# A change to a kernel

A Trainium2 kernel in raw Bass. Each change is traced through the code before it is run; then its result is given, and at the end why.

## The inputs

From the reference program:

~~~python
kernel_name = 'mk_xattn_seq_d4_seqx_r4_90f5fc'
~~~

The reference program's inputs, by name, type and shape:

~~~text
x: float32 [8, 256, 512]
ctx_2048: float32 [8, 256, 512]
mask_Bx1x2048_bf1: bool [8, 1, 512]
mask_BxS2_ik0: int32 [8, 256]
mask_Bx1xSxS2_ff0: float32 [8, 1, 256, 256]
L0_xattn_Wq: float32 [256, 256]
L0_xattn_bq: float32 [256]
L0_xattn_Wk: float32 [256, 256]
L0_xattn_bk: float32 [256]
L0_xattn_Wv: float32 [256, 256]
L0_xattn_bv: float32 [256]
L1_xattn_q_w: float32 [512, 512]
L1_xattn_q_b: float32 [512]
L1_xattn_kv_w: float32 [512, 1024]
L1_xattn_kv_b: float32 [1024]
L1_xattn_out_w: float32 [512, 512]
L1_xattn_out_b: float32 [512]
L1_xattn_postnorm_w: float32 [512]
L1_xattn_mlp_w1: float32 [512, 2048]
L1_xattn_mlp_b1: float32 [2048]
L1_xattn_mlp_w2: float32 [2048, 512]
L1_xattn_mlp_b2: float32 [512]
L2_xattn_Wq: float32 [512, 512]
L2_xattn_bq: float32 [512]
L2_xattn_Wk: float32 [512, 128]
L2_xattn_bk: float32 [128]
L2_xattn_Wv: float32 [512, 128]
L2_xattn_bv: float32 [128]
L2_xattn_Wo: float32 [512, 512]
L2_xattn_bo: float32 [512]
L2_xattn_gamma: float32 [512]
L2_xattn_beta: float32 [512]
L3_xattn_Wq: float32 [256, 256]
L3_xattn_Wk: float32 [256, 256]
L3_xattn_Wv: float32 [256, 256]
L3_xattn_Wo: float32 [256, 256]
L3_xattn_ln_q_g: float32 [256]
L3_xattn_ln_q_b: float32 [256]
L3_xattn_ln_kv_g: float32 [256]
L3_xattn_ln_kv_b: float32 [256]
L3_xattn_ffn_ln_g: float32 [256]
L3_xattn_ffn_ln_b: float32 [256]
L3_xattn_W1: float32 [256, 512]
L3_xattn_b1: float32 [512]
L3_xattn_W2: float32 [512, 256]
L3_xattn_b2: float32 [256]
~~~

## The kernel

This version passes the check below. Parts that the changes do not touch are left out, as marked.

~~~python
import numpy as np
import concourse.bass as bass
from concourse import mybir
from contextlib import ExitStack
COLS = [("bq0", 2), ("bk0", 2), ("qb1", 4), ("kb1", 4), ("pn1", 4), ("mb1", 16), ("bq2", 4), ("bk2", 1),
        ("gkv3", 2), ("bkv3", 2), ("gf3", 2), ("bf3", 2), ("b13", 4), ("b23", 2)]
ROWS = [("bv0", 256), ("vb1", 512), ("ob1", 512), ("mb2", 512), ("bv2", 128), ("bo2", 512), ("g2", 512), ("be2", 512),
        ("gq3", 256), ("bq3", 256)]
B, HALVES = 8, 2
NEG = 1e30
class Engine:
    def __init__(self, sem):
        self.ops, self.sem, self.n, self.seen = [], sem, 0, {}
    def wait(self, *tokens):
        for t in tokens:
            if t is None:
                continue
            if isinstance(t, list):
                self.wait(*t)
                continue
            sem, value = t
            if self.seen.get(id(sem), 0) < value:
                self.seen[id(sem)] = value
                self.ops.append(lambda e, s=sem, v=value: e.wait_ge(s, v))
    def do(self, f, *waits):
        self.wait(*waits)
        self.n += 1
        self.ops.append(lambda e: f(e).then_inc(self.sem, 1))
        return (self.sem, self.n)
    def quiet(self, f, *waits):
        self.wait(*waits)
        self.ops.append(f)
    def last(self):
        return (self.sem, self.n) if self.n else None
# ... lines 35 to 37 left out
class Dma(Engine):
    def __init__(self, sems, engine=None):
# ... lines 40 to 43 left out
    def go(self, out, in_, *waits):
        i = self.k % len(self.sems)
        self.k += 1
        s = self.sems[i]
        if self.count[i]:
            self.wait((s, self.count[i]))
        self.wait(*waits)
        self.count[i] += 16
        self.ops.append(lambda e: e.dma_start(out, in_).then_inc(s, 16))
        return (s, self.count[i])
# ... lines 54 to 81 left out
def build_program(nc, I, out, batches=B):
    fp32, bf16, u8, i32 = mybir.dt.float32, mybir.dt.bfloat16, mybir.dt.uint8, mybir.dt.int32
    ALU, ACT, AX = mybir.AluOpType, mybir.ActivationFunctionType, mybir.AxisListType
    ctx = ExitStack()
    with ctx:
        sem = lambda n: ctx.enter_context(nc.semaphore(n))
        pe, act, dve, pool = Engine(sem("s_pe")), Engine(sem("s_act")), Engine(sem("s_dve")), Engine(sem("s_pool"))
        sp = Dma([sem(f"s_dma{i}") for i in range(48)])
        pq = Dma([sem(f"s_pdma{i}") for i in range(16)], pool)
        aq = Dma([sem(f"s_adma{i}") for i in range(16)], act)
        PS = ctx.enter_context(nc.psum_tensor("PS", [128, 8, 512], fp32))
# ... lines 93 to 103 left out
        sb_of = lambda c, layer="": (lambda n, shape, dt=fp32: c.enter_context(nc.sbuf_tensor(layer + n, shape, dt)))
        sbg = sb_of(ctx)
# ... lines 106 to 127 left out
        for e in (act, dve):
            e.wait(t_cols)
        pe.wait(t_id, t_ones, t_idb)
# ... lines 131 to 136 left out
        def barrier(moved=None):
            tokens = [x.last() for x in (pe, act, dve, pool)] + (transfers() if moved is None else moved)
            for x in (pe, act, dve, pool, sp):
                x.wait(*tokens)
        def load_rows(sb, names):
            r = {}
            for n in names:
# ... lines 144 to 146 left out
                dve.wait(sp.go(t[:, :], I["rows"][0:1, a:a + w].broadcast_to([128, w])))
            return r
        loaded = {}
        def load_w(sb, name, k, n, chunk=None):
            t = sb("w_" + name, [128, k, n])
            loaded[name] = []
            for c in range(0, n, chunk or n):
                x = slice(c, c + (chunk or n))
                loaded[name].append(aq.go(t[:, :, x], I[name].rearrange("(k p) n -> p k n", p=128)[:, :, x]))
            return t
        def project(bank, lo, hi, pairs, *waits):
            pe.wait(bank.free, *waits)
            for i, (l, r) in enumerate(pairs[:-1]):
                pe.quiet(lambda e, l=l, r=r, i=i: e.matmul(bank.t[:, lo:hi], l, r, start=(i == 0), stop=False,
                                                           skip_group_check=True))
# ... lines 162 to 174 stand in the diff
            return [t_F, d1, d2]
        def stack(dst, free, T, t_T, scr, parts, nt, d, cols_):
            view = scr.t[0:128 * 3 * nt * cols_].rearrange("(i n p q) -> i n p q", i=3, n=nt, p=128)
            w = sp.go(view.rearrange("i n p q -> p i n q"), T, t_T, scr.free)
            ready = []
            for rows, i in parts:
                ready.append(sp.go(rows, view[i].rearrange("n (h d) q -> d (n h) q", d=d), w, free))
            scr.free = ready
            return w, ready
        def stack_rows(free, T, t_T, scr, parts):
            view = scr.t[0:128 * 3 * 512].rearrange("(i d h q) -> i d h q", i=3, d=16, h=8)
            w = [sp.go(view[i].rearrange("d h q -> h d q"), T[:, i, :], t_T[i], scr.free) for i in range(3)]
            ready = []
            for rows, i, n, same in parts:
                src = view[i:i + 1].broadcast_to([n, 16, 8, 512]) if same else view[i:i + n].rearrange("i d h q -> (i d) h q")
# ... lines 190 to 192 left out
        def transposes(dsts, srcs, bank, *waits):
            pe.wait(bank.free, *waits)
# ... lines 195 to 197 left out
        def maxima_rows(M, t_M, nh, nqt, SP, MT, Q):
# ... lines 199 to 202 left out
            b_ = dve.do(lambda e: e.scalar_tensor_tensor(out=r[:, :, :], in0=m[:, :, :], scalar=-1.0, in1=m3[:, 0], op0=ALU.mult,
# ... lines 204 to 207 left out
            def turn():
                bank = bankA.next()
                pe.wait(bank.free, d_)
# ... lines 211 to 224 left out
        class Sums:
# ... lines 226 to 235 left out
            def put(self, d, at, src, t):
                x = sp.go(d.t[0][at[0]:at[1], at[2]:at[3]], src, t, d.free)
# ... lines 238 to 241 left out
            def fetch(self, d):
                d.s = self.small.next()
                d.fetched = sp.go(d.s.t[:, :], self.dense(d.t[0]), d.tokens, d.s.free)
            def invert(self, d):
                s = d.s
                b_ = dve.do(lambda e: e.reciprocal(s.t[:, :], s.t[:, :]), d.fetched)
                c_ = sp.go(self.dense(d.t[1]), s.t[:, :], b_)
                s.free = [c_]
                d.tokens = [c_]
# ... lines 251 to 269 stand in the diff
            pass
        tail = []
        def pipeline(items, a0, a1, a2, c, p, spans=((0.0, 0.9), (0.0, 0.8), (0.05, 0.8), (0.0, 1.0), (0.0, 1.0)),
                     keep=False, begin=nop):
            n = len(items)
            stages = (a0, a1, a2, c, p)
            first = 0 if a0 else 1
            for i in range(first, n + 4):
                lists = []
                for s, (f, span) in enumerate(zip(stages, spans)):
                    k = i - s
                    if f is None:
# ... lines 282 to 309 left out
        def attend(it, heads, nkt, w, scale, Pring, lhs, vones, spread=4, bankS=bankS):
            steps = []
            pend = []
            def scores(h):
                def f():
# ... lines 315 to 317 left out
                    for c0 in range(0, nkt, per):
                        bank = bankC.next()
                        pe.wait(bank.free, it.t_rows, it.st.ready, it.t_stack)
# ... lines 321 to 336 left out
            def values(g, kt):
                def f():
                    four = pend[4 * g:4 * g + 4]
                    if kt == 0:
                        it.bv = bankV if vones else bankVV.next()
                        pe.wait(it.bv.free)
                    bv = it.bv
                    pe.wait(*[P.ready for _, P in four], it.t_V)
                    if vones:
                        pe.wait(bankS.free if kt == 0 else None)
# ... lines 347 to 379 left out
        def layer0():
            with ExitStack() as lc:
# ... lines 382 to 388 left out
                T = Ring([Slot(sb(f"T{i}", [128, 3, 512], bf16)) for i in range(2)])
                F = Ring([Slot(sb(f"F{i}", [128, 512])[:, :]) for i in range(2)])
# ... lines 391 to 402 left out
                sm = sb("sm", [128, 16])
# ... lines 404 to 406 left out
                def a1(it):
# ... lines 408 to 411 left out
                    def load():
                        s.X, s.C, s.mk8, s.mk, s.mb = X.next(), C.next(), MK8.next(), MK.next(), MB.next()
                        s.tX = pq.go(s.X.t[:, :, :], I["x"][it.b].rearrange("(n p) t -> p n t", p=128), s.X.free)
                        s.tC = pq.go(s.C.t[:, :, :], I["ctx"][it.b].rearrange("(n p) t -> p n t", p=128), s.C.free)
                        t8 = pq.go(s.mk8.t[:, :], I["mask0"][it.b].broadcast_to([128, 512]), s.mk8.free)
                        s.tmk = dve.do(lambda e: e.tensor_copy(s.mk.t[:, :], s.mk8.t[:, :]), t8, s.mk.free)
                        s.tmb = dve.do(lambda e: e.tensor_scalar(s.mb.t[:, :], s.mk.t[0:1, :], -1.0, NEG, ALU.add, ALU.mult),
# ... lines 419 to 421 left out
                    def qk(w, wn, src, tsrc, bias, scr, parts):
                        hold = {}
                        def f():
                            bank, Tn, Fn = bankA.next(), T.next(), F.next()
# ... lines 426 to 433 stand in the diff
                            tk = split3([Tn.t[:, i, :] for i in range(3)], Fn, a)
                            wr, ready = stack_rows(it.st.free, Tn.t, tk, scr.next(), parts)
                            Tn.free = wr
                            it.t_stack += ready
                        return [f, (g, 0.04)]
                    def vproj(tp):
                        def f():
                            bank = bankA.next()
                            for k in range(2):
                                tt = 2 * tp + k
                                t = project(bank, 128 * k, 128 * k + 128,
                                            [(s.C.t[:, c, tt * 128:tt * 128 + 128], wv[:, c, it.h * 128:it.h * 128 + 128])
                                             for c in range(2)], s.tC, loaded["WvT0"])
# ... lines 447 to 450 left out
                            for k in range(2):
                                src = bank.t[:, 128 * k:128 * k + 128].rearrange("p (h d) -> p h d", d=16)
# ... lines 453 to 474 left out
                def a2(it):
                    QS, KS = it.st.t
                    steps = []
                    tk = []
                    def smax(h, qt):
                        def f():
                            bank = bankA.next()
                            t = pe.do(lambda e: e.matmul(bank.t[:, :], QS[0:97, h, qt * 128:qt * 128 + 128], KS[0:97, h, :],
                                                         start=True, stop=True), bank.free, it.t_stack, it.st.ready)
                            d = dve.do(lambda e: e.tensor_reduce(it.m.t[:, qt, h:h + 1], bank.t[:, :], AX.X, ALU.max), t, it.m.free)
                            bank.free = [d]
                            tk.append(d)
                            it.last_s = t
# ... lines 488 to 542 left out
                    def f1(n):
                        def f():
                            a = dve.do(lambda e: e.tensor_tensor_reduce(
                                out=Xt[:, n, :], in0=Xt[:, n, :], in1=mk[:, :], scale=1.0, scalar=0.0, op0=ALU.mult,
                                op1=ALU.add, accum_out=sm[:, n:n + 1]), s.tX, s.tmk, dve.last(), act.last(), pool.last(), s.xread)
                            b_ = act.do(lambda e: e.activation(o[:, n, :], Xt[:, n, :], ACT.Square,
                                                               accum_out=sm[:, 2 + n:3 + n]), a, OUT.free, act.last())
                            s.d = [b_] if n == 0 else s.d + [b_]
                            if n == 1:
                                s.n = dve.do(lambda e: e.tensor_reduce(sm[:, 4:5], mk[:, :], AX.X, ALU.add))
                        return f
                    def f2():
                        t = dve.do(lambda e: e.reciprocal(sm[:, 5:6], sm[:, 4:5]), s.n)
                        t = dve.do(lambda e: e.tensor_scalar(sm[:, 6:10], sm[:, 0:4], sm[:, 5:6], None, ALU.mult), t, s.d)
                        t1 = dve.do(lambda e: e.tensor_tensor(sm[:, 10:12], sm[:, 6:8], sm[:, 6:8], ALU.mult), t)
                        t2 = dve.do(lambda e: e.tensor_tensor(sm[:, 12:14], sm[:, 8:10], sm[:, 10:12], ALU.subtract), t1)
                        s.t3 = dve.do(lambda e: e.tensor_scalar(sm[:, 12:14], sm[:, 12:14], 0.0, 1e-5, ALU.max, ALU.add), t2)
                    def f3(n):
                        def f():
                            if n == 0:
                                s.te, s.tm, s.t4, s.rf = {}, {}, {}, []
                            m, x, y = me[:, n, :], ex[:, n, :], o[:, n, :]
                            s.tm[n] = dve.do(lambda e: e.tensor_tensor(m, m, RB.t[:, n, :], ALU.mult), s.t_me, s.t_rb)
                            t2 = pool.do(lambda e: e.tensor_tensor(x, x, RB.t[:, n, :], ALU.mult), s.t_me, s.t_rb)
                            s.rf += [s.tm[n], t2]
                            if n == 1:
                                RB.free = s.rf
                            t = dve.do(lambda e: e.tensor_tensor(y, m, m, ALU.mult), s.tm[n], s.d)
                            s.te[n] = [t, t2]
                        return f
                    def f3b(n):
                        def f():
                            x, y = ex[:, n, :], o[:, n, :]
                            t = dve.do(lambda e: e.tensor_tensor(x, x, y, ALU.subtract), s.te[n])
                            s.te[n] = dve.do(lambda e: e.tensor_scalar(x, x, 0.0, None, ALU.max), t)
                            if n == 1:
                                s.t4 = act.do(lambda e: e.activation(ex[:, :, :], ex[:, :, :], ACT.Sqrt), list(s.te.values()))
                                s.t5 = act.do(lambda e: e.activation(sm[:, 14:16], sm[:, 12:14], ACT.Sqrt), s.t3)
# ... lines 581 to 595 left out
                        def f():
                            x = Xt[:, n, :]
                            q = pool if n else dve
                            a = q.do(lambda e: e.tensor_tensor(x, x, me[:, n, :], ALU.add), s.last[n], s.tm[n])
                            s.last[n] = q.do(lambda e: e.tensor_tensor(o[:, n, :], x, mk[:, :], ALU.mult), a)
                            if n == 0:
                                last = list(s.last.values())
                                s.X.free = s.mk.free = s.me.free = last
                                OUT.free = [sp.go(x1[it.b].rearrange("(n p) t -> p n t", p=128), o[:, :, :], last)]
# ... lines 605 to 614 left out
        def layer1a():
            with ExitStack() as lc:
# ... lines 617 to 633 left out
                F = Ring([Slot(sb(f"F{i}", [128, 512])) for i in range(2)])
# ... lines 635 to 643 left out
                sm = sb("sm", [128, 4])
# ... lines 645 to 650 left out
                def a1(it):
# ... lines 652 to 656 left out
                    def load():
# ... lines 658 to 669 left out
                        def f():
                            bank = bankA.next()
                            t = transposes([bank.t[:, q * 128:q * 128 + 128] for q in range(4)],
                                           [s.L.t[:, tt, q * 128:q * 128 + 128] for q in range(4)], bank, s.tL)
                            a = act.do(lambda e: e.activation(s.H.t[:, :, 256 + tt * 128:384 + tt * 128],
                                                              bank.t[:, :].rearrange("p (a b) -> p a b", a=4), ACT.Copy),
                                       t, s.H.free)
                            bank.free = [a]
                            s.tH.append(a)
                        return f
                    def qk(w, wn, bias, dsts, T, scr, nc_, lo):
                        hold = {"tk": []}
                        def f(o):
                            og = 2 * it.h + o
                            if o == 0:
                                hold["T"] = T.next()
                                for x in (act, dve, pool):
                                    x.wait(hold["T"].free)
                            Tn = hold["T"]
                            bank, Fn = bankA.next(), F.next()
                            t = project(bank, 0, nc_, [(w[:, c, og * 128:og * 128 + 128], s.H.t[:, c, lo:lo + nc_])
# ... lines 691 to 698 stand in the diff
                            Tn, (Fn, Fv, a) = hold["T"], hold[o]
                            hold["tk"].append(split3([Tn.t[:, i, o, :] for i in range(3)], Fv, a))
                            Fn.free = Fv.free
                            if o == 1:
                                wr, ready = stack(None, it.st.free, Tn.t[:, :, :, :], hold["tk"], scr.next(),
                                                  [(d[32 * r:32 * r + 32, :, :], i) for d, order in dsts for r, i in enumerate(order)],
                                                  2, 32, nc_)
                                Tn.free = [wr]
# ... lines 707 to 709 left out
                        def f():
                            bank = bankA.next()
                            t = project(bank, 0, 256, [(s.H.t[:, c, tt * 128:tt * 128 + 128],
                                                        wv[:, c, it.h * 256:it.h * 256 + 256]) for c in range(4)], s.tH, loaded["v_w1"])
                            d = dve.do(lambda e: e.tensor_tensor(it.vv.t[:, tt, :], bank.t[:, 0:256],
                                                                 rows["vb1"][:, it.h * 256:it.h * 256 + 256], ALU.add),
                                       t, it.vv.free)
                            bank.free = [d]
                            it.t_V.append(d)
                            s.H.free = [t]
# ... lines 720 to 731 left out
                def a2(it):
                    QA, QB, KA, KB = it.st.t
                    tk = []
                    def smax(h, qt):
                        def f():
                            bank = bankA.next()
                            t = pe.do(lambda e: e.matmul(bank.t[:, :], QA[0:97, h, qt * 128:qt * 128 + 128], KA[0:97, h, :],
                                                         start=True, stop=True), bank.free, it.t_stack, it.st.ready)
                            d = dve.do(lambda e: e.tensor_reduce(it.m.t[:, qt, h:h + 1], bank.t[:, :], AX.X, ALU.max), t, it.m.free)
                            bank.free = [d]
                            tk.append(d)
# ... lines 743 to 768 left out
                def p(it):
                    s = it.s
                    def fet():
                        sums.fetch(it.sums)
                    def inv():
                        sums.invert(it.sums)
                    def spread():
# ... lines 776 to 784 left out
                    def f0():
# ... lines 786 to 788 left out
                    def f1():
                        s.sq, s.banks = [], []
                        L, j = s.L.t, s.at.t.rearrange("p (a b) q -> p a (b q)", a=2)
# ... lines 792 to 796 left out
                        for tt, (bank, t1) in enumerate(s.banks):
                            a = dve.do(lambda e, tt=tt, bank=bank: e.tensor_tensor(L[:, tt, :], bank.t[:, :], L[:, tt, :],
                                                                                 ALU.add), t1)
                            bank.free = [a]
                            b_ = dve.do(lambda e, tt=tt: e.tensor_tensor(L[:, tt, :], L[:, tt, :], rows["ob1"][:, :], ALU.add), a)
# ... lines 802 to 814 stand in the diff
                sb = sb_of(lc, "l1b_")
                rows = load_rows(sb, ["mb2"])
                w1 = load_w(sb, "mlp_w1", 4, 2048, 256)
# ... lines 818 to 823 left out
                for b in range(0, batches, 2):
# ... lines 825 to 827 left out
                    ty = sp.go(yn.t[:, 0:n4, :], y1[b:b + nb].rearrange("b (n p) t -> p (b n) t", p=128), yn.free)
# ... lines 829 to 840 left out
                    for o in range(16):
# ... lines 842 to 844 left out
                        a = act.do(lambda e, o=o, bank=bank: e.activation(H1.t[:, o, 0:w], bank.t[:, 0:w], ACT.Gelu_apprx_tanh,
                                                                          bias=col["mb1"][:, o:o + 1]), t, H1.free)
# ... lines 847 to 849 left out
                    last = []
# ... lines 851 to 865 left out
        def layer2():
            with ExitStack() as lc:
# ... lines 868 to 876 left out
                T = Ring([Slot(sb(f"T{i}", [128, 3, 2, 256], bf16)) for i in range(2)])
                F = Ring([Slot(sb(f"F{i}", [128, 256])[:, :]) for i in range(2)])
# ... lines 879 to 892 left out
                st_ = sb("st", [128, 2, 6])
                mv = sb("mv", [128, 2, 2])
                rs = sb("rs", [128, 2])
# ... lines 896 to 901 left out
                def a0(it):
                    s = it.s
                    def load():
# ... lines 905 to 915 left out
                        def f():
                            bank = bankA.next()
                            t = transposes([bank.t[:, q * 128:q * 128 + 128] for q in range(4)],
                                           [s.X.t[:, tt, q * 128:q * 128 + 128] for q in range(4)], bank, s.tX)
                            a = act.do(lambda e: e.activation(s.XT.t[:, :, tt * 128:tt * 128 + 128],
                                                              bank.t[:, :].rearrange("p (a b) -> p a b", a=4), ACT.Copy),
                                       t, s.XT.free)
                            bank.free = [a]
                            s.tXT = [a] if tt == 0 else s.tXT + [a]
                        return f
                    return [] if it.h else [load, nop, nop, nop, xt(0), xt(1), masks]
                def a1(it):
# ... lines 928 to 932 left out
                    if it.h == 0:
                        s.ks, s.vv = KSR.next(), VV.next()
                        s.t_k, s.t_V = [], []
# ... lines 936 to 943 stand in the diff
                        def f(o):
                            og = 2 * it.h + o
                            if o == 0:
                                hold["T"] = T.next()
                                for x in (act, dve, pool):
                                    x.wait(hold["T"].free)
                            t, *hold[o] = project3(wq, "Wq2", og * 128, s.XT.t, s.tXT, col["bq2"][:, og:og + 1], hold["T"], o)
# ... lines 951 to 957 stand in the diff
                                                  [(Q[16 * r:16 * r + 16, :, :], i) for r, i in enumerate([0, 1, 2, 0, 1, 0])],
                                                  2, 16, 256)
                                Tn.free = [wr]
                                it.t_stack += ready + s.t_k
                        return [lambda: f(0), (lambda: g(0), 0.04), lambda: f(1), (lambda: g(1), 0.04)]
                    def k():
                        hold = {}
                        def f():
                            Tn = T.next()
                            for x in (act, dve, pool):
                                x.wait(Tn.free)
# ... lines 969 to 975 stand in the diff
                                              1, 16, 256)
                            Tn.free = [wr]
                            s.t_k = ready + s.ks.ready
                        return [f, (g, 0.04)]
                    def v():
                        bank = bankA.next()
                        for tt in range(2):
                            t = project(bank, 128 * tt, 128 * tt + 128,
                                        [(s.C.t[:, c, tt * 128:tt * 128 + 128], wv[:, c, :]) for c in range(4)], s.tC,
# ... lines 985 to 997 left out
                def a2(it):
                    s, Q = it.s, it.qs.t
                    tk = []
                    def smax(hp, qt):
                        def f():
                            bank = bankA.next()
                            pe.wait(bank.free, it.t_stack, it.qs.ready)
# ... lines 1005 to 1028 left out
                def c(it):
                    s, Q = it.s, it.qs.t
                    pend, steps = [], []
                    def scores(kv, kt):
                        def f():
# ... lines 1034 to 1038 left out
                            add = []
# ... lines 1040 to 1051 left out
                            Pk.ready.append(act.do(lambda e: e.activation(Pk.t[:, kt, :, :], Pk.t[:, kt, :, :], ACT.Exp,
                                                                          scale=0.25), add))
                        return f
                    def values(g, kt):
                        def f():
                            two = pend[2 * g:2 * g + 2]
                            if kt == 0:
                                it.bv = bankVV.next()
                                pe.wait(it.bv.free)
                            pe.wait(*[x.ready for x in two], s.t_V)
# ... lines 1062 to 1100 left out
                def p(it):
                    s = it.s
                    def fet():
                        sums.fetch(it.sums)
                    def inv():
                        sums.invert(it.sums)
                    def spread():
# ... lines 1108 to 1117 left out
                    def f0():
# ... lines 1119 to 1121 left out
                    def f1(tt):
                        def f():
# ... lines 1124 to 1127 left out
                            a = dve.do(lambda e: e.tensor_tensor(y, bank.t[:, :], s.X.t[:, tt, :], ALU.add), t, Y.free)
                            bank.free = [a]
                            a = dve.do(lambda e: e.tensor_tensor(y, y, rows["bo2"][:, :], ALU.add), a)
                            a = dve.do(lambda e: e.bn_stats(st_[:, tt, :], y), a)
                            a = dve.do(lambda e: e.bn_aggr(mv[:, tt, :], st_[:, tt, :]), a)
                            s.a = [a] if tt == 0 else s.a + [a]
                            if tt == 1:
# ... lines 1135 to 1142 stand in the diff
                            a = dve.do(lambda e: e.tensor_scalar(y, y, mv[:, tt, 0:1], rs[:, tt:tt + 1], ALU.subtract, ALU.mult),
                                       s.t_rs)
                            a = dve.do(lambda e: e.tensor_tensor(y, y, rows["g2"][:, :], ALU.mult), a)
                            a = dve.do(lambda e: e.tensor_tensor(y, y, rows["be2"][:, :], ALU.add), a)
                            s.last = [a] if tt == 0 else s.last + [a]
# ... lines 1148 to 1154 stand in the diff
                sb = sb_of(lc, "l3_")
                rows = load_rows(sb, ["gq3", "bq3"])
                wq, wk, wv, wo = (load_w(sb, n, 2, 256) for n in ("Wq3", "Wk3", "Wv3", "Wo3"))
# ... lines 1158 to 1164 stand in the diff
                QT = Ring([Slot((sb(f"QT{i}", [128, 2, 512]), sb(f"KT{i}", [128, 2, 512]))) for i in range(2)])
                ST = Ring([Slot((sb(f"QS{i}", [128, 8, 512], bf16), sb(f"KS{i}", [128, 8, 512], bf16))) for i in range(3)])
                st_ = sb("st", [128, 8, 6])
                mv = sb("mv", [128, 8, 2])
                rs = sb("rs", [128, 8])
                T = Ring([Slot(sb(f"T{i}", [128, 3, 512], bf16)) for i in range(2)])
                F = Ring([Slot(sb(f"F{i}", [128, 512])[:, :]) for i in range(1)])
# ... lines 1172 to 1181 left out
                HTT = Slot(sb("HTT", [128, 2, 512]))
# ... lines 1183 to 1185 left out
                mv2 = sb("mv2", [128, 4, 2])
                rs2 = sb("rs2", [128, 4])
# ... lines 1188 to 1192 left out
                def a0(it):
                    s = it.s
                    def load():
                        s.X, s.qn, s.kn, s.qt = X.next(), QN.next(), KN.next(), QT.next()
                        s.tX = pq.go(s.X.t[:, :, :], x3[it.b].rearrange("(n p) t -> p n t", p=128), s.X.free)
# ... lines 1198 to 1207 stand in the diff
                            t = transposes([bank.t[:, (2 * k + cc) * 128:(2 * k + cc) * 128 + 128] for k in range(2) for cc in range(2)],
                                           [s.X.t[:, cc, (2 * tp + k) * 128:(2 * tp + k) * 128 + 128] for k in range(2) for cc in range(2)],
                                           bank, s.tX)
                            d = dve.do(lambda e: e.tensor_tensor(s.qn.t[:, 2 * tp:2 * tp + 2, :],
                                                                 bank.t[:, :].rearrange("p (a b) -> p a b", a=2),
                                                                 pos[:, 2 * tp:2 * tp + 2, :], ALU.add), t, s.qn.free)
                            bank.free = [d]
                            s.X.free = [t]
                            for k in range(2):
                                tt = 2 * tp + k
# ... lines 1218 to 1226 stand in the diff
                            a = dve.do(lambda e: e.tensor_scalar(q, q, mv[:, tt, 0:1], rs[:, tt:tt + 1], ALU.subtract, ALU.mult),
                                       s.t_rs)
                            a = dve.do(lambda e: e.tensor_tensor(q, q, rows["gq3"][:, :], ALU.mult), a)
                            s.tq.append(dve.do(lambda e: e.tensor_tensor(q, q, rows["bq3"][:, :], ALU.add), a))
                            s.tk.append(dve.do(lambda e: e.tensor_scalar(k, k, mv[:, 4 + tt, 0:1], rs[:, 4 + tt:5 + tt],
                                                                         ALU.subtract, ALU.mult), s.t_rs))
                        return f
                    def tr(cc):
                        def f():
# ... lines 1236 to 1239 left out
                            t = transposes([bank.t[:, tt * 128:tt * 128 + 128] for tt in range(4)],
                                           [s.qn.t[:, tt, cc * 128:cc * 128 + 128] for tt in range(4)], bank, s.tq)
# ... lines 1242 to 1245 left out
                            t = transposes([bank.t[:, tt * 128:tt * 128 + 128] for tt in range(4)],
                                           [s.kn.t[:, tt, cc * 128:cc * 128 + 128] for tt in range(4)], bank, s.tk)
                            a = act.do(lambda e, bank=bank: e.activation(KTt[:, cc, :], bank.t[:, :], ACT.Identity,
                                                                         bias=col["bkv3"][:, cc:cc + 1],
                                                                         scale=col["gkv3"][:, cc:cc + 1]), t, s.qt.free)
                            bank.free = [a]
# ... lines 1252 to 1258 stand in the diff
                    QS, KS = it.st.t
                    it.t_stack, it.t_V = [], []
                    steps = []
                    def qk(w, wn, k_, scr, parts):
                        hold = {}
                        def f():
                            src, ts = s.qt.t[k_], (s.t_kt if k_ else s.t_qt)
                            bank, Tn, Fn = bankA.next(), T.next(), F.next()
# ... lines 1267 to 1274 stand in the diff
                            tk = split3([Tn.t[:, i, :] for i in range(3)], Fn, a)
                            wr, ready = stack_rows(it.st.free, Tn.t, tk, scr.next(), parts)
                            Tn.free = wr
# ... lines 1278 to 1300 left out
                def a2(it):
                    QS, KS = it.st.t
                    tk = []
                    def smax(h, qt):
                        def f():
                            bank = bankA.next()
                            t = pe.do(lambda e: e.matmul(bank.t[:, :], QS[0:97, h, qt * 128:qt * 128 + 128], KS[0:97, h, :],
                                                         start=True, stop=True), bank.free, it.t_stack, it.st.ready)
                            d = dve.do(lambda e: e.tensor_reduce(it.m.t[:, qt, h:h + 1], bank.t[:, :], AX.X, ALU.max), t, it.m.free)
                            bank.free = [d]
                            tk.append(d)
# ... lines 1312 to 1345 left out
                def p(it):
                    s = it.s
                    def fet():
                        sums.fetch(it.sums)
                    def inv():
                        sums.invert(it.sums)
                    def spread():
# ... lines 1353 to 1360 left out
                    def f0():
                        s.t_at = [q.do(lambda e, n=n: e.tensor_tensor(s.nc.t[:, n, :], s.nc.t[:, n, :], RB.t[:, n, :], ALU.mult),
                                       s.t_nc, s.t_rb) for n, q in enumerate((dve, pool))]
                        RB.free = s.t_at
                    def f1(tt):
                        def f():
# ... lines 1367 to 1369 left out
                            q = s.qn.t[:, tt, :]
                            a = dve.do(lambda e: e.tensor_tensor(q, bank.t[:, 0:256], q, ALU.add), t)
                            bank.free = [a]
                            a = dve.do(lambda e: e.bn_stats(st2[:, tt, :], q), a)
                            a = dve.do(lambda e: e.bn_aggr(mv2[:, tt, :], st2[:, tt, :]), a)
                            s.a = [a] if tt == 0 else s.a + [a]
# ... lines 1376 to 1384 stand in the diff
                            s.t_rs2, HH.free))
                    def f3(cc):
                        def f():
# ... lines 1388 to 1392 left out
                            a = act.do(lambda e, bank=bank: e.activation(HTT.t[:, cc, :], bank.t[:, :], ACT.Identity,
                                                                         bias=col["bf3"][:, cc:cc + 1],
                                                                         scale=col["gf3"][:, cc:cc + 1]), t, HTT.free)
# ... lines 1396 to 1420 left out
                    def f5(cc):
                        def f():
# ... lines 1423 to 1425 left out
                            d = dve.do(lambda e: e.scalar_tensor_tensor(
                                out=RT.t[:, cc, :], in0=bank.t[:, :], scalar=col["b23"][:, cc:cc + 1], in1=RT.t[:, cc, :],
                                op0=ALU.add, op1=ALU.add), t, s.t_rt)
                            bank.free = [d]
                            s.last = [d] if cc == 0 else s.last + [d]
                            if cc == 1:
# ... lines 1432 to 1438 stand in the diff
        layer0()
        layer1a()
        layer1b()
# ... lines 1442 to 1445 left out
        def _(e):
            sp.run(e)
# ... lines 1448 to 1459 left out
def lay_out(i):
# ... lines 1461 to 1475 left out
    pos = np.zeros((512, 256), np.float32)
# ... lines 1477 to 1505 left out
~~~

## The check

Each version is built for the chip and then run in the instruction-level simulator with its race detector on. The run must end, and the outputs must be finite and agree with the reference within bounds. A version can fail by a data race, a semaphore race, a deadlock, NaN or inf, wrong values, a read of memory that it has not written, or a refusal by the build. The simulator fills memory that was never written with NaN and refuses most reads of bytes that still belong to an earlier tile.

## Change 1, to the kernel above

~~~diff
--- before.py
+++ after.py
@@ -162,13 +162,18 @@
             l, r = pairs[-1]
             return pe.do(lambda e: e.matmul(bank.t[:, lo:hi], l, r, start=(len(pairs) == 1), stop=True,
                                             skip_group_check=True))
-        def evacuate(src, t_src, T0, F, bias=None):
+        def evacuate(src, t_src, T0, F, bias=None, whole=False):
             b = 0.0 if bias is None else bias
             a0 = act.do(lambda e: e.activation(T0, src, ACT.Identity, bias=b), t_src)
-            return a0, act.do(lambda e: e.activation(F.t, src, ACT.Identity, bias=b), F.free)
-        def split3(T, F, t_F):
+            if whole:
+                return [act.do(lambda e: e.activation(F.t, src, ACT.Identity, bias=b), F.free)]
+            if bias is None:
+                return [dve.do(lambda e: e.tensor_tensor(F.t, src, T0, ALU.subtract), a0, F.free)]
+            return [dve.do(lambda e: e.scalar_tensor_tensor(out=F.t, in0=src, scalar=bias, in1=T0, op0=ALU.add,
+                                                            op1=ALU.subtract), a0, F.free)]
+        def split3(T, F, t_F, whole=False):
             f = F.t
-            d0 = dve.do(lambda e: e.tensor_tensor(f, f, T[0], ALU.subtract), t_F)
+            d0 = dve.do(lambda e: e.tensor_tensor(f, f, T[0], ALU.subtract), t_F) if whole else t_F
             d1 = dve.do(lambda e: e.tensor_copy(T[1], f), d0)
             d2 = pool.do(lambda e: e.tensor_tensor(T[2], f, T[1], ALU.subtract), d1)
             F.free = [d2]
@@ -251,19 +256,26 @@
             def spread(self, d, dst, lo, hi, rep, free):
                 x = sp.go(dst, d.t[1][lo:hi, None, :].broadcast_to([hi - lo, rep, self.w]), d.tokens, free)
                 return x
-        magic = sbg("magic", [128, 3, 8])
-        def rstd_of(ms, var, eps, scale, *waits):
+        magic_ = {n: sbg("magic_" + n, [128, 3, 8]) for n in ("in", "out")}
+        def rstd_steps(magic, ms, var, eps, scale, waits, done):
             n = ms.shape[1]
             x, y, z = (magic[:, i, 0:n] for i in range(3))
-            t = dve.do(lambda e: e.tensor_scalar(x, var, scale, eps, ALU.mult, ALU.add), *waits, dve.last())
-            t = dve.do(lambda e: e.tensor_scalar(z.bitcast(i32), x.bitcast(i32), 1, None, ALU.arith_shift_right), t)
-            t = dve.do(lambda e: e.tensor_scalar(y.bitcast(i32), z.bitcast(i32), -1.0, float(0x5f3759df), ALU.mult, ALU.add), t)
-            for k in range(3):
-                t = dve.do(lambda e: e.tensor_tensor(z, y, y, ALU.mult), t)
-                t = dve.do(lambda e: e.tensor_tensor(z, z, x, ALU.mult), t)
-                t = dve.do(lambda e: e.tensor_scalar(z, z, -0.5, 1.5, ALU.mult, ALU.add), t)
-                t = dve.do(lambda e, o=ms if k == 2 else y: e.tensor_tensor(o, y, z, ALU.mult), t)
-            return t
+            hold = {}
+            def guess():
+                t = dve.do(lambda e: e.tensor_scalar(x, var, scale, eps, ALU.mult, ALU.add), waits(), dve.last())
+                t = dve.do(lambda e: e.tensor_scalar(z.bitcast(i32), x.bitcast(i32), 1, None, ALU.arith_shift_right), t)
+                hold["t"] = dve.do(lambda e: e.tensor_scalar(y.bitcast(i32), z.bitcast(i32), -1.0, float(0x5f3759df), ALU.mult,
+                                                             ALU.add), t)
+            def newton(k):
+                def f():
+                    t = dve.do(lambda e: e.tensor_tensor(z, y, y, ALU.mult), hold["t"])
+                    t = dve.do(lambda e: e.tensor_tensor(z, z, x, ALU.mult), t)
+                    t = dve.do(lambda e: e.tensor_scalar(z, z, -0.5, 1.5, ALU.mult, ALU.add), t)
+                    hold["t"] = dve.do(lambda e, o=ms if k == 2 else y: e.tensor_tensor(o, y, z, ALU.mult), t)
+                    if k == 2:
+                        done(hold["t"])
+                return f
+            return [guess, newton(0), newton(1), newton(2)]
         class Item:
             pass
         def nop():
@@ -426,8 +438,8 @@
                             t = project(bank, 0, 512, [(w[:, c, it.h * 128:it.h * 128 + 128], src()[:, c, :]) for c in range(2)],
                                         tsrc(), loaded[wn])
                             act.wait(Tn.free)
-                            a0, a1_ = evacuate(bank.t[:, :], t, Tn.t[:, 0, :], Fn, bias[:, it.h:it.h + 1])
-                            bank.free = [a1_]
+                            a1_ = evacuate(bank.t[:, :], t, Tn.t[:, 0, :], Fn, bias[:, it.h:it.h + 1])
+                            bank.free = a1_
                             hold["x"] = (Tn, Fn, a1_)
                         def g():
                             Tn, Fn, a = hold["x"]
@@ -691,8 +703,8 @@
                                                        for c in range(4)], s.tH, loaded[wn])
                             Fv = Slot(Fn.t[:, 0:nc_])
                             Fv.free = Fn.free
-                            a0, a1_ = evacuate(bank.t[:, 0:nc_], t, Tn.t[:, 0, o, :], Fv, bias[:, og:og + 1])
-                            bank.free = [a1_]
+                            a1_ = evacuate(bank.t[:, 0:nc_], t, Tn.t[:, 0, o, :], Fv, bias[:, og:og + 1])
+                            bank.free = a1_
                             s.H.free = [t]
                             hold[o] = (Fn, Fv, a1_)
                         def g(o):
@@ -802,13 +814,16 @@
                             s.sq.append(act.do(lambda e, tt=tt: e.activation(j[:, tt, :], L[:, tt, :], ACT.Square,
                                                                              accum_out=sm[:, tt:tt + 1]), b_, t, dve.last()))
                         s.at.free = [t, s.sq[-1]]
+                    rstd = rstd_steps(magic_["out"], sm[:, 2:4], sm[:, 0:2], 1e-6, 1.0 / 512, lambda: s.sq,
+                                      lambda t: setrs(t))
+                    def setrs(t):
+                        s.t_rs = t
                     def f2():
-                        L = s.L.t
-                        t = rstd_of(sm[:, 0:2], sm[:, 0:2], 1e-6, 1.0 / 512, s.sq)
-                        last = [dve.do(lambda e, tt=tt: e.tensor_scalar(L[:, tt, :], L[:, tt, :], sm[:, tt:tt + 1],
+                        L, t = s.L.t, s.t_rs
+                        last = [dve.do(lambda e, tt=tt: e.tensor_scalar(L[:, tt, :], L[:, tt, :], sm[:, 2 + tt:3 + tt],
                                                                         None, ALU.mult), t) for tt in range(2)]
                         s.L.free = [pq.go(y1[it.b].rearrange("(n p) t -> p n t", p=128), L[:, :, :], last)]
-                    return [nop, fet, nop, nop, inv, nop, nop, nop, spread, nop, nop, nop, f0, nop, nop, nop, f1, nop, nop, f2]
+                    return [nop, fet, nop, nop, inv, nop, nop, nop, spread, nop, nop, nop, f0, nop, nop, nop, f1, nop] + rstd + [f2]
                 pipeline(items_of(), None, a1, a2, c, p, begin=begin)
         def layer1b():
             with ExitStack() as lc:
@@ -936,8 +951,8 @@
                     def project3(w, wn, o, src, ts, bias, Tn, i_):
                         bank, Fn = bankA.next(), F.next()
                         t = project(bank, 0, 256, [(w[:, c, o:o + 128], src[:, c, :]) for c in range(4)], ts, loaded[wn])
-                        a0, a1_ = evacuate(bank.t[:, 0:256], t, Tn.t[:, 0, i_, :], Fn, bias)
-                        bank.free = [a1_]
+                        a1_ = evacuate(bank.t[:, 0:256], t, Tn.t[:, 0, i_, :], Fn, bias, True)
+                        bank.free = a1_
                         return t, Fn, a1_
                     def q():
                         hold = {"tk": []}
@@ -951,7 +966,7 @@
                             s.XT.free = [t]
                         def g(o):
                             Tn, (Fn, a) = hold["T"], hold[o]
-                            hold["tk"].append(split3([Tn.t[:, i, o, :] for i in range(3)], Fn, a))
+                            hold["tk"].append(split3([Tn.t[:, i, o, :] for i in range(3)], Fn, a, True))
                             if o == 1:
                                 Q = it.qs.t
                                 wr, ready = stack(None, it.qs.free, Tn.t[:, :, :, :], hold["tk"], scrq.next(),
@@ -969,7 +984,7 @@
                             hold["x"] = (Tn, *project3(wk, "Wk2", 0, s.C.t, s.tC, col["bk2"][:, 0:1], Tn, 0)[1:])
                         def g():
                             Tn, Fn, a = hold["x"]
-                            tk = split3([Tn.t[:, i, 0, :] for i in range(3)], Fn, a)
+                            tk = split3([Tn.t[:, i, 0, :] for i in range(3)], Fn, a, True)
                             K = s.ks.t
                             wr, ready = stack(None, s.ks.free, Tn.t[:, :, 0:1, :], tk, scrk.next(),
                                               [(K[16 * r:16 * r + 16, :, :], i) for r, i in enumerate([0, 0, 0, 1, 1, 2])],
@@ -1135,8 +1150,9 @@
                                 s.at.free = [t]
                                 s.X.free = [a]
                         return f
-                    def f2():
-                        s.t_rs = rstd_of(rs[:, :], mv[:, :, 1], 1e-6, 1.0, s.a)
+                    def setrs(t):
+                        s.t_rs = t
+                    rstd = rstd_steps(magic_["out"], rs[:, :], mv[:, :, 1], 1e-6, 1.0, lambda: s.a, setrs)
                     def f3(tt):
                         def f():
                             y = Y.t[:, tt, :]
@@ -1148,7 +1164,7 @@
                             if tt == 1:
                                 Y.free = [sp.go(x3[it.b].rearrange("(n p) t -> p n t", p=128), Y.t[:, :, :], s.last)]
                         return f
-                    return [nop, nop, fet, nop, nop, inv, nop, nop, spread, nop, nop, f0, nop, nop, nop, f1(0), f1(1), nop, f2, f3(0), f3(1)]
+                    return [nop, nop, fet, nop, nop, inv, nop, nop, spread, nop, nop, f0, nop, nop, nop, f1(0), f1(1)] + rstd + [f3(0), f3(1)]
                 pipeline(items_of(), a0, a1, a2, c, p, ((0.0, 0.9), (0.0, 0.65), (0.1, 0.72), (0.0, 1.0), (0.0, 1.0)), keep=True)
         def layer3():
             with ExitStack() as lc:
@@ -1158,7 +1174,8 @@
                 w1 = load_w(sb, "W13", 2, 512)
                 w2 = load_w(sb, "W23", 4, 256)
                 pos = sb("pos", [128, 4, 256])
-                dve.wait(sp.go(pos[:, :, :], I["pos"].rearrange("(n p) c -> p n c", p=128)))
+                t_pos = sp.go(pos[:, :, :], I["pos"].rearrange("(n p) c -> p n c", p=128))
+                dve.wait(t_pos)
                 X = Ring([Slot(sb(f"X{i}", [128, 2, 512])) for i in range(1)])
                 QN = Ring([Slot(sb(f"QN{i}", [128, 4, 256])) for i in range(3)])
                 KN = Ring([Slot(sb(f"KN{i}", [128, 4, 256])) for i in range(1)])
@@ -1198,10 +1215,14 @@
                         s.tC = pq.go(s.kn.t[:, :, :], I["ctxT"][it.b].rearrange("(n p) t -> p n t", p=128), s.kn.free)
                         s.ln = []
                     def kn():
-                        a = dve.do(lambda e: e.tensor_tensor(s.kn.t[:, :, :], s.kn.t[:, :, :], pos[:, :, :], ALU.add), s.tC)
-                        for tt in range(4):
-                            b_ = dve.do(lambda e, tt=tt: e.bn_stats(st_[:, 4 + tt, :], s.kn.t[:, tt, :]), a)
-                            s.ln.append(dve.do(lambda e, tt=tt: e.bn_aggr(mv[:, 4 + tt, :], st_[:, 4 + tt, :]), b_))
+                        s.t_kn = pool.do(lambda e: e.tensor_tensor(s.kn.t[:, :, :], s.kn.t[:, :, :], pos[:, :, :], ALU.add), s.tC,
+                                         t_pos)
+                    def kst(lo):
+                        def f():
+                            for tt in range(lo, lo + 2):
+                                b_ = dve.do(lambda e, tt=tt: e.bn_stats(st_[:, 4 + tt, :], s.kn.t[:, tt, :]), s.t_kn)
+                                s.ln.append(dve.do(lambda e, tt=tt: e.bn_aggr(mv[:, 4 + tt, :], st_[:, 4 + tt, :]), b_))
+                        return f
                     def qn(tp):
                         def f():
                             bank = bankA.next()
@@ -1218,9 +1239,10 @@
                                 b_ = dve.do(lambda e, tt=tt: e.bn_stats(st_[:, tt, :], s.qn.t[:, tt, :]), d)
                                 s.ln.append(dve.do(lambda e, tt=tt: e.bn_aggr(mv[:, tt, :], st_[:, tt, :]), b_))
                         return f
-                    def rstd():
-                        s.t_rs = rstd_of(rs[:, :], mv[:, :, 1], 1e-5, 1.0, s.ln)
+                    def setrs(t):
+                        s.t_rs = t
                         s.tq, s.tk = [], []
+                    rstd = rstd_steps(magic_["in"], rs[:, :], mv[:, :, 1], 1e-5, 1.0, lambda: s.ln, setrs)
                     def norm(tt):
                         def f():
                             q, k = s.qn.t[:, tt, :], s.kn.t[:, tt, :]
@@ -1252,7 +1274,8 @@
                             s.t_kt.append(a)
                             s.kn.free = [t]
                         return f
-                    return [] if it.h else [load, nop, nop, nop, kn, qn(0), qn(1), nop, rstd, norm(0), norm(1), norm(2), norm(3), nop, tr(0), tr(1)]
+                    return [] if it.h else ([load, nop, nop, kn, nop, qn(0), qn(1), kst(0), kst(2)] + rstd
+                                             + [norm(0), norm(1), norm(2), norm(3), nop, tr(0), tr(1)])
                 def a1(it):
                     s = it.s
                     it.st, it.vv, it.m = ST.next(), VV.next(), M.next()
@@ -1267,8 +1290,8 @@
                             t = project(bank, 0, 512, [(w[:, c, it.h * 128:it.h * 128 + 128], src[:, c, :]) for c in range(2)], ts,
                                         loaded[wn])
                             act.wait(Tn.free)
-                            a0, a1_ = evacuate(bank.t[:, :], t, Tn.t[:, 0, :], Fn)
-                            bank.free = [a1_]
+                            a1_ = evacuate(bank.t[:, :], t, Tn.t[:, 0, :], Fn)
+                            bank.free = a1_
                             hold["x"] = (Tn, Fn, a1_)
                         def g():
                             Tn, Fn, a = hold["x"]
@@ -1376,9 +1399,10 @@
                             if tt == 3:
                                 s.nc.free = [t]
                         return f
-                    def f2():
-                        s.t_rs2 = rstd_of(rs2[:, :], mv2[:, :, 1], 1e-5, 1.0, s.a)
+                    def setrs2(t):
+                        s.t_rs2 = t
                         s.th = []
+                    rstd = rstd_steps(magic_["out"], rs2[:, :], mv2[:, :, 1], 1e-5, 1.0, lambda: s.a, setrs2)
                     def f2b(tt):
                         return lambda: s.th.append(dve.do(lambda e: e.tensor_scalar(
                             HH.t[:, tt, :], s.qn.t[:, tt, :], mv2[:, tt, 0:1], rs2[:, tt:tt + 1], ALU.subtract, ALU.mult),
@@ -1432,7 +1456,7 @@
                                 G.free = [t]
                                 RT.free = [sp.go(out[it.b].rearrange("(n p) t -> p n t", p=128), RT.t[:, :, :], s.last)]
                         return f
-                    return ([nop, nop, fet, nop, nop, nop, inv, nop, nop, nop, spread, nop, nop, nop, nop, nop, nop, f0, nop, nop] + [f1(i) for i in range(4)] + [nop, f2]
+                    return ([nop, nop, fet, nop, nop, nop, inv, nop, nop, nop, spread, nop, nop, nop, nop, nop, nop, f0, nop, nop] + [f1(i) for i in range(4)] + [nop] + rstd
                             + [f2b(i) for i in range(4)] + [nop, f3(0), f3(1), nop] + [f4(i) for i in range(4)]
                             + [nop, nop, nop, nop, nop, nop, f5(0), f5(1)])
                 pipeline(items_of(), a0, a1, a2, c, p, begin=begin)
~~~

### Trace

1. The hunks in order.
- `evacuate`/`split3`: without `whole`, DVE writes `F.t = src (+bias) - T0` from PSUM and `split3` drops `d0`; the returned list no longer holds `a0`.
- `rstd_of` becomes four pipeline steps; the scratch is two tensors, `magic_in` and `magic_out`, each [128, 3, 8].
- Layer 0 and layer 1a `qk`: `bank.free = a1_`, now a DVE token.
- Layer 1a `p`: the result moves to `sm[:, 2:4]`, scratch `magic_["out"]`.
- Layer 2 `project3`, `q`, `k`: `whole=True`.
- Layer 2 `p`: `rstd` in steps, scratch "out".
- Layer 3: `t_pos` is named; `kn` moves to GpSimd; `kst(0)`, `kst(2)` are new; `rstd` in `a0` uses "in", in `p` uses "out"; `qk` takes the DVE path without bias.

2. Are the new `evacuate` operands legal? Each DVE instruction has one PSUM tensor input (`src`) and one SBUF tensor input (`T0`, bf16). The Trainium skill, "PSUM — Partial Sum Buffer", limits VectorE to one PSUM tensor input and exempts pointer scalars, so `scalar=bias` does not count. All operands span 128 partitions from partition 0. Shapes agree: [128, 512] in layers 0 and 3, [128, nc_] through `Fv` in layer 1a.

3. Does ACT meet DVE on the bank? ACT reads `src` in `a0` after `t_src`. The DVE instruction waits `a0, F.free`, so it starts after ACT has finished both the PSUM read and the write of `T0`. `bank.free` is the DVE token, and `project` begins with `pe.wait(bank.free, *waits)`; both readers precede the next matmul. The write of `F.t` waits `F.free = [d2]`, the GpSimd read of the previous trip. With layer 3's one-slot `F` ring this holds when `g` of one `qk` is traced before `f` of the next, as `[f, (g, 0.04)]` orders them in layer 0; layer 3's own list is left out.

4. Values. The old path formed `src + bias` in fp32 and then subtracted `T[0]`. The new one computes `(src + bias) - T0` with `op0=ALU.add, op1=ALU.subtract`, or `src - T0` without bias. Then `T[1] = bf16(f)` and `T[2] = f - T[1]` follow as before. The three terms still sum to the projection.

5. Removed waits on the path without `whole`. `split3` returns `[t_F, d1, d2]`, and `stack_rows` sends `T[:, 0, :]` after `t_T[0]`. That was `(a0, a1_)` or `a1_`; it is now the DVE token, which waited on `a0`, so the DMA is ordered after the write of `T0`. `d1` waits `t_F`, which closes the same-engine read of `f`. Is the DVE write of `T[1]` still after the earlier DMA read of that slot? In layer 0 `act.wait(Tn.free)` precedes `a0`, and the chain `a0` → DVE subtract → `d1` → `d2` carries it. In layer 1a all three engines wait on `hold["T"].free` directly.

6. The `whole` path of layer 2. ACT issues `a0` (writes `T0`), then the write of `F.t` with only `F.free` as a wait; only the second token is returned. `d0` on DVE reads `T[0]` after waiting on that second token. Is `a0` covered? Both increment `s_act` on completion: if `a0` is count n, the token is n+1, and the value n+1 needs both increments, since the PSUM page of the Trainium skill gives the ScalarE queue as strict FIFO and engine-attached increments as firing at completion. The same count covers `bank.free` and the `stack` DMA, which also waits `d1`, itself after `d0`.

7. `rstd_steps` inside one chain. `guess` waits `waits(), dve.last()`, evaluated when the step is traced, so `s.sq`, `s.a`, `s.ln` are filled by then: `f1`, `f1(1)`, `kst(2)` and `f1(3)` stand before `rstd` in their lists. Each instruction waits on its predecessor; `newton(0..2)` continue from `hold["t"]`, and `k == 2` writes `ms` and calls `done`. In layer 1a `setrs` is defined after the call but looked up late through the lambda. `dve.last()` orders the new write of `x` after every earlier DVE read of the scratch.

8. Can another chain overwrite the scratch between steps? Layers 1a and 2 have one user each. Layer 3 has two, `a0` and `p`, and they hold separate tensors "in" and "out". Widths: n = 2, 2, 8 and 4, all within 8. Stage s handles item `k = i - s` per trip, so one stage has one item open at a time; the merge of the lists (lines 282 to 309) is left out.

9. `sm` in layer 1a is [128, 4]; columns 2 and 3 are in bounds. `newton(2)` writes them before `f2` reads with wait `t = s.t_rs`. The next write comes after the next `guess`, whose `dve.last()` covers the reads in `f2`. The next ACT write of `sm[:, 0:2]` waits `dve.last()`, which covers the read in `guess`. Whether lines left out use `sm[:, 2:4]` is not printed.

10. `rs`, `mv` across items. Layer 2: `newton(2)` of batch b+1 writes `rs` after a `guess` that waits on all earlier DVE work, including `f3(1)` of batch b. `bn_aggr` of batch b+1 rewrites `mv`, read by `f3` of batch b; it waits on a chain of later DVE tokens whose counts on `s_dve` exceed those reads. Layer 3 `mv`, `mv2` close by the same counting: each `bn_aggr` waits on its own `bn_stats`, issued after the earlier `norm` or `f2b`.

11. `kn` on GpSimd. Operands are SBUF fp32 [128, 4, 256], in place, with no PSUM operand. It waits `s.tC` and `t_pos`, the two DMAs that write its inputs. Batch 0: `load`, then `kn`, then `kst(0)` covers tt 0, 1 and `kst(2)` covers tt 2, 3, filling `mv[:, 4:8]`; `qn(0)`, `qn(1)` fill rows 0 to 3; `s.ln` has 8 tokens before `guess`. Each `bn_stats` of `kst` waits `s.t_kn`. `norm` rewrites `k` in place after `s.t_rs`, which descends from `s.ln`, hence from `s.t_kn`. Batch 1 reuses the single `KN` slot: its load waits `s.kn.free = [t]`, the transposes after `s.tk`. Batch 7 repeats this. The add is partition-local on DMA-written data, so no GpSimd core reads another core's output.

12. Deadlock? Every wait names a token traced earlier, and each engine runs in trace order, so no cycle forms. The GpSimd wait on `s.tC` follows the `dma_start` issued from the same queue. SBUF grows by one tensor of 3·8·4 = 96 bytes per partition; the total cannot be formed from the printed lines.

13. No printed line shows a fault. The riskiest new access is the DVE read of the bank and of `T0` in `evacuate`, closed by its waits `a0, F.free` and by `bank.free = a1_`. Next come the split scratch, closed by the separate "in" and "out" tensors, and the GpSimd add, closed by `s.tC, t_pos`. The remaining doubt lies in the changed interleaving of steps through lines left out. The forecast is a pass.

Verdict before the run: it passes the check (chance of passing: 80 in 100).

### Result

The version passed the check.

## Why change 1 passed

A near version failed with a data race:

~~~text
PsumBankConflict: PSUM bank conflict (core 0): Activation READ(PS) and the earlier DVE READ(PS) both use PSUM bank 0, partitions 0-31, and nothing orders them: the earlier instruction is DVE instruction #3 and engine Activation is only synchronized with DVE instructions through #0.
[cut]
~~~

From that version to this one (the hunks that bear on the fault; 3 others are left out):

~~~diff
--- before.py
+++ after.py
@@ -163,15 +163,16 @@
             return pe.do(lambda e: e.matmul(bank.t[:, lo:hi], l, r, start=(len(pairs) == 1), stop=True,
                                             skip_group_check=True))
-        def evacuate(src, t_src, T0, F, bias=None, on_dve=True):
+        def evacuate(src, t_src, T0, F, bias=None, whole=False):
             b = 0.0 if bias is None else bias
             a0 = act.do(lambda e: e.activation(T0, src, ACT.Identity, bias=b), t_src)
-            if not on_dve:
+            if whole:
                 return [act.do(lambda e: e.activation(F.t, src, ACT.Identity, bias=b), F.free)]
             if bias is None:
-                return [a0, dve.do(lambda e: e.tensor_copy(F.t, src), t_src, F.free)]
-            return [a0, dve.do(lambda e: e.tensor_scalar(F.t, src, bias, None, ALU.add), t_src, F.free)]
-        def split3(T, F, t_F):
+                return [dve.do(lambda e: e.tensor_tensor(F.t, src, T0, ALU.subtract), a0, F.free)]
+            return [dve.do(lambda e: e.scalar_tensor_tensor(out=F.t, in0=src, scalar=bias, in1=T0, op0=ALU.add,
+                                                            op1=ALU.subtract), a0, F.free)]
+        def split3(T, F, t_F, whole=False):
             f = F.t
-            d0 = dve.do(lambda e: e.tensor_tensor(f, f, T[0], ALU.subtract), t_F)
+            d0 = dve.do(lambda e: e.tensor_tensor(f, f, T[0], ALU.subtract), t_F) if whole else t_F
             d1 = dve.do(lambda e: e.tensor_copy(T[1], f), d0)
             d2 = pool.do(lambda e: e.tensor_tensor(T[2], f, T[1], ALU.subtract), d1)
~~~

The easiest place to break is `evacuate`, where ACT and DVE now both read the same PSUM bank. The waits `a0, F.free` keep it right: the DVE subtract starts only after ACT's `e.activation(T0, src, ...)` has completed, and `bank.free = a1_` holds the next matmul until DVE has read.

The near version had `dve.do(lambda e: e.tensor_scalar(F.t, src, bias, None, ALU.add), t_src, F.free)`. ACT and DVE each waited on the matmul token `t_src` and not on each other. The message reports that state: an Activation read and a DVE read of PSUM bank 0, partitions 0-31, with ACT synchronized with DVE only through #0. It names no source lines; DVE instruction #3 is likely this `tensor_scalar` in layer 0's `qk`, which passes a bias.

The deciding rule is in the message and in the Trainium skill, "PSUM — Partial Sum Buffer": two engines on one bank and quadrant collide, read against read included, and readers can get wrong data on trn2. In the kernel before the change both reads of `src` were on ACT, so no second engine read the bank; the `whole` path keeps that. Reading `T0` makes the wait on `a0` a data dependency too. A chip run of this version: not run.

The trace in hindsight. The forecast was right. Step 3 decided it: "The DVE instruction waits `a0, F.free`", the wait that the near version lacked. Step 13 ranked this access as the riskiest.

Step 5 is false in one detail: before the change `t_T[0]` was always `a1_`, never the pair `(a0, a1_)`, since every printed caller unpacked the pair and passed `a1_` on to `split3`. Its conclusion about the new DVE token stands.

Among the steps that rested on left-out lines: step 3 (order of `f` and `g` with layer 3's one-slot `F` ring), step 8 (the merge of the lists in `pipeline`), step 9 (other users of `sm[:, 2:4]`) and step 12 (the SBUF total). The run settles these for the build and the simulator: the space fits, the values agree and no race was reported under the new interleaving. It settles nothing about the chip.

To carry over. When a PSUM evacuation is split between ACT and DVE, check that one reader waits on the other's token and not merely on the matmul, since two reads of one bank and quadrant collide. Check also that the token freeing the bank covers both readers.
